# A change to a kernel

A Trainium2 kernel in raw Bass. Each change is traced through the code before it is run; then its result is given, and at the end why.

## The inputs

From the reference program:

~~~python
kernel_name = 'mk_adj_preln_d1_adj_128_a03a24'
_drawn_inputs = setup_inputs
def setup_inputs(seed: int = 0):
    np.random.seed(seed)
    _w = jnp.asarray
    def _rec_inputs():
        import jax
        import jax.numpy as jnp
        _gk = jax.random.key(seed)
        x = -0.000929 + 1 * jax.random.normal(jax.random.fold_in(_gk, 1), (8192, 128), jnp.float32)
        _a = jax.random.bernoulli(jax.random.fold_in(_gk, 2), 0.000976562, (8192, 8192))
        _a = jnp.logical_or(_a, jnp.eye(8192, dtype=bool))
        _af = _a.astype(jnp.float32)
        _af = _af * jax.random.uniform(jax.random.fold_in(_gk, 3), (8192, 8192), jnp.float32, 0.05, 1e+09)
        adj = _af
        return x, adj
    x, adj = _rec_inputs()
    def _L0_gnn_setup():
        import jax, jax.numpy as jnp
        import numpy as np
        N, F_IN, F_OUT, H = (8192, 128, 128, 4)
        NEG = -1000000000.0
        key = jax.random.key(seed)
        k1, k2, k3, k4, k5 = jax.random.split(key, 5)
        x = jax.random.normal(k1, (N, F_IN), dtype=jnp.float32)
        edge = jax.random.uniform(k2, (N, N)) < 0.05
        mask = jnp.where(edge, 0.0, NEG).astype(jnp.float32)
        def xavier(k, shape, fan_in, fan_out):
            lim = float(np.sqrt(6.0 / (fan_in + fan_out)))
            return jax.random.uniform(k, shape, minval=-lim, maxval=lim, dtype=jnp.float32)
        W = xavier(k3, (H, F_IN, F_OUT), F_IN, F_OUT)
        a_src = xavier(k4, (H, F_OUT), F_OUT, 1)
        a_tgt = xavier(k5, (H, F_OUT), F_OUT, 1)
        return {'x': x, 'mask': mask, 'W': W, 'a_src': a_src, 'a_tgt': a_tgt}
    _L0_gnn_all = _L0_gnn_setup()
    _L0_gnn_in = {k: v for k, v in _L0_gnn_all.items() if k in ('W', 'a_src', 'a_tgt', )}
    del _L0_gnn_all
    return {
        "x": x,
        "adj": adj,
        "L0_gnn_W": _L0_gnn_in["W"],
        "L0_gnn_a_src": _L0_gnn_in["a_src"],
        "L0_gnn_a_tgt": _L0_gnn_in["a_tgt"],
    }
def setup_inputs(seed=0):
    import zlib
    import numpy as np
    out = dict(_drawn_inputs(seed))
    spreads = {}
    factors = {}
    for name, (base, spread) in spreads.items():
        noise = np.random.default_rng([zlib.crc32(name.encode()), seed]).standard_normal(out[name].shape)
        drawn = base * np.exp(spread * noise) if base else spread * noise
        out[name] = jnp.asarray(drawn.astype(out[name].dtype))
    for name, factor in factors.items():
        out[name] = (out[name] * factor).astype(out[name].dtype)
    return out
~~~

## The kernel

This version passes the check below. Parts that the changes do not touch are left out, as marked.

~~~python
import math
from contextlib import ExitStack
import concourse.bass as bass
from concourse import mybir
P = 128
F32 = mybir.dt.float32
BF16 = mybir.dt.bfloat16
I32 = mybir.dt.int32
U32 = mybir.dt.uint32
ALU = mybir.AluOpType
ACT = mybir.ActivationFunctionType
AX = mybir.AxisListType
EPS = 1e-5
SLOPE = 0.2
KAPPA = 2.0 ** -5
GAP = 16.5 / KAPPA
UNDERFLOW = 105.0
ROUNDING = 2.0 ** -22
PART = 0.25
E_BIAS = -1.0 - 2.0 * math.log(2.0)
class Arena:
    def __init__(self, tensor, start=0):
        self.tensor, self.at = tensor, start
# ... lines 24 to 37 left out
def gat_kernel(nc, x, adj, W, a_src, a_tgt, out):
    N, F = x.shape
    H, _, O = W.shape
    NT = N // P
    CH = 8
    NC = NT // CH
    assert F == P and O == P and H * O == 512 and NT % (2 * CH) == 0
    with ExitStack() as ctx:
        def sb(name, shape, dt=F32):
            return ctx.enter_context(nc.sbuf_tensor(name, shape, dt))
# ... lines 48 to 56 left out
        c["arena"] = sb("arena", [P, 52200])
# ... lines 58 to 61 left out
        c["psum"] = [ctx.enter_context(nc.psum_tensor(f"ps{b}", [P, 1024], F32)) for b in range(4)]
        peaked_path(nc, ctx, c, W, a_src, a_tgt, dense_path(nc, ctx, c))
def peaked_path(nc, ctx, c, W, a_src, a_tgt, dense):
    N, F, H, O, NT = (c[k] for k in ("N", "F", "H", "O", "NT"))
    w_sb, wst, ident, ones, mean, rstd, nmr, flag = (
        c[k] for k in ("w_sb", "wst", "ident", "ones", "mean", "rstd", "nmr", "flag"))
    x_t, out_t, adj_r = (c[k] for k in ("x_t", "out_t", "adj_r"))
    NP = 4
    PT = NT // NP
    G = 8
    RT = NT // G
    RC = RT * P
    NQ = 3
    WIDE = NQ * P
    BODY = 3
    WIDTHS = [1] + [NQ] * 20 + [2, 1]
    STRIPS = len(WIDTHS)
    LOOP_END = BODY * 6
    RING = 12
    AHEAD = RING - G
    LEAD = 3
    FRONT = [(0, 0), (1, 0), (2, 0), (0, 1), (1, 1), (0, 2), (2, 1), (1, 2), (2, 2)]
# ... lines 84 to 86 left out
    LAST_SLOT = 8
    XT = NT // (RING - LAST_SLOT)
    QUAD = 4
    PAIRS = NT // 2
    EARLY = 3
    EARLY_TILES = EARLY * QUAD
    SUMS = [(k * QUAD, (k + 1) * QUAD) for k in range(EARLY + 1)] + [(k * RT, (k + 1) * RT) for k in range(2, G)]
    def sem(name):
        return ctx.enter_context(nc.semaphore(name))
    sums = nc.dram_tensor("sums", [N + P, F], F32).ap()
    sums_t = sums.rearrange("(t p) f -> p t f", p=P)
    sums_rows = sums.rearrange("(p t) f -> p (t f)", p=P)
    ZERO = (N + P) // P * F // 13
    A = Arena(c["arena"])
# ... lines 101 to 103 left out
    acc = A.take([RT * WIDE])
# ... lines 105 to 107 left out
    first = A.take([1])
    cert = A.take([BODY, NQ, G + 1])
    hist = A.take([NT, G + 1])
    cmx = A.take([BODY, NQ])
    in_range = A.take([BODY, NQ])
    junk = A.take([NQ, G])
    base = A.take([NQ])
    found = A.take([NQ])
    idx = A.take([BODY, NQ])
    same = A.take([NQ, P])
    later = A.take([NQ])
    target = A.take([BODY, NQ], U32)
    rows = A.take([BODY, NQ, F1])
    zero = rows.rearrange("p i q f -> p (i q f)")[:, 0:ZERO]
    small = A.take([4])
# ... lines 123 to 130 left out
    B = Arena(c["arena"], S0 + (RING - 1) * RT * WIDE)
    a_row = B.take([2, H, O])
    a_w = B.take([2, H, O])
    stats = B.take([NT, 6])
    assert B.at <= S0 + RING * RT * WIDE
    D = Arena(c["arena"], S0)
    agg = D.take([NT, F])
# ... lines 138 to 141 left out
    s1 = D.take([4, 2, O])
    assert D.at <= S0 + LAST_SLOT * RT * WIDE
    e, s2, x_rows = [], [], []
    for b in range(RING - LAST_SLOT):
        X = Arena(c["arena"], S0 + (LAST_SLOT + b) * RT * WIDE)
        if b < 2:
            e.append(X.take([2, H, O]))
        else:
            s2 += [X.take([2, 2, O]), X.take([2, 2, O])]
        x_rows.append(X.take([XT, O]))
# ... lines 152 to 154 left out
        if b == RING - LAST_SLOT - 1:
            X.at -= XT * O
            hot = X.take([EARLY_TILES * P])
        assert X.at <= S0 + (LAST_SLOT + b + 1) * RT * WIDE
    turned_ps = [c["psum"][b][:, :].rearrange("p (t i) -> p t i", i=P) for b in (0, 1, 3)]
    cells_ps = c["psum"][2]
    idx_ps = c["psum"][2][:, 0:NQ * P].rearrange("p (q i) -> p q i", i=P)
    sum_ps = c["psum"][2][:, 512:512 + NQ * F1].rearrange("p (q f) -> p q f", f=F1)
    v_ps = [c["psum"][b][:, :].rearrange("p (t h o) -> p t h o", t=2, h=H) for b in range(3)]
    agg_ps = [c["psum"][3][:, b * QUAD * P:(b + 1) * QUAD * P] for b in range(2)]
    norm_ps = c["psum"][2][:, 1024 - 2 * H:1024]
    bad_ps = agg_ps[0]
    m_last = v_ps[(PAIRS - 3) % 3][:, :, 0:2, :]
    s2_last = agg_ps[1][:, 0:2 * O].rearrange("p (t o) -> p t o", t=2)
    open_in = ident[:, :].bitcast(BF16)
# ... lines 170 to 175 left out
    s_ident = sem("ident_set")
# ... lines 177 to 184 left out
    f_in = [sem(f"slot{n}_landed") for n in range(RING)]
    f_end = [sem(f"last_strip{r}_landed") for r in range(G)]
    f_turn = sem("chunk_turned")
    f_exp = sem("chunk_exped")
    f_kept = sem("cert_kept")
    f_h = sem("h_tile")
    f_acc = sem("pieces_max")
    f_acc0 = sem("first_set_of_two_pieces_max")
    f_max = sem("substrip_max")
    f_mt = sem("maxima_turned")
    f_mx = sem("column_max")
    f_nb = sem("bias_ready")
    f_up = sem("place_in_range")
    f_hit = sem("ranges_hit")
    f_base = sem("range_found")
# ... lines 200 to 205 left out
    f_target = sem("target_rows")
    f_rows = sem("summands_ready")
    f_added = sem("summands_added")
    w_pool = sem("waited_gpsimd")
# ... lines 210 to 233 left out
    d_begin = sem("peaked_path_done")
    def number(g, i):
        return g * BODY + i
    def block_of(t):
        return [k for k, (t0, t1) in enumerate(SUMS) if t0 <= t < t1][0]
    def former_of(g, i):
        return (g, i - 1) if i else (g - 1, BODY - 1)
    def latter_of(g, i):
        return (g, i + 1) if i + 1 < BODY else (g + 1, 0)
    def known(g):
        return isinstance(g, int)
    def first_strip(g, i):
        return known(g) and number(g, i) == 0
    def last_strip(g, i):
        return known(g) and number(g, i) == STRIPS - 1
    def subs(g, i):
        return WIDTHS[number(g, i)] if known(g) else NQ
    def split(g, i):
        return subs(g, i) == NQ and (not known(g) or number(g, i) >= 2)
    def sets_to(g, i):
        return sum(WIDTHS[:number(g, i)]) if known(g) else number(g, i) * NQ - (NQ - WIDTHS[0])
    def strips_of(engine, body):
        for i in range(BODY):
            body(0, i)
        with engine.Fori(1, LOOP_END // BODY) as g:
            for i in range(BODY):
                body(g, i)
        for Q in range(LOOP_END, STRIPS):
            body(Q // BODY, Q % BODY)
    def slot(i, r):
        return (i * G + r) % RING
    def landed(g, i, r):
        return g * (16 * BODY * G // RING) + 16 * ((i * G + r) // RING + 1)
    def wait_landed(engine, g, i, r):
        if last_strip(g, i):
            engine.wait_ge(f_end[r], 16)
        else:
            engine.wait_ge(f_in[slot(i, r)], landed(g, i, r))
    def piece(g, i, r):
        nq = subs(g, i)
        if last_strip(g, i):
            return ring[:, slot(former_of(g, i)[1], r), RT * (WIDE - P):RT * WIDE].rearrange("p (t j) -> p t j", t=RT)
        return ring[:, slot(i, r), 0:RT * nq * P].rearrange("p (t j) -> p t j", t=RT)
    def acc_of(nq):
        return acc[:, 0:RT * nq * P].rearrange("p (t j) -> p t j", t=RT)
    def order(nq):
        if nq == 1:
            return [(r, 0) for r in range(G)]
        if nq == NQ:
            return FRONT + [(r, q) for r in range(LEAD, G) for q in range(nq)]
        return [(r, q) for q in range(nq) for r in range(LEAD)] + [(r, q) for r in range(LEAD, G) for q in range(nq)]
    def buffer_of(g, i, n):
        return ((sets_to(g, i) if known(g) else WIDTHS[0] - NQ) * G + n) % BUFFERS
    def at(g, i, n):
        return sets_to(g, i) * G + n
    def turned_before(g, i, r):
        old = r - AHEAD if r >= AHEAD else r - AHEAD + G
        prior = former_of(g, i) if r >= AHEAD else former_of(*former_of(g, i))
        last = max(n for n, (rr, _) in enumerate(order(subs(*prior))) if rr == old)
        return at(*prior, last + 1)
    def flag_of(engine):
        return engine.value_load(flag[0:1, 0:1], min_val=0, max_val=1)
    def h_of(w):
        return h[:, 2 * w:2 * w + 2, 0:F].unsqueeze(2).to_broadcast([P, 2, H, O])
    def added_before(engine, g, i):
        if not known(g) or number(g, i) > 1:
            engine.wait_ge(f_added, sets_to(*former_of(g, i)) * 16)
    def index_at(g, i):
        if known(g) and number(g, i) in SOON:
            return SOON[number(g, i)]
        nq = subs(g, i)
        return IDX_AT[nq], SUM_AT[nq], COPY_AT[nq]
    IDX_AT = {1: 1, 2: 5, 3: 8}
    SUM_AT = {1: 2, 2: 7, 3: 13}
    COPY_AT = {1: 2, 2: 8, 3: 15}
    SOON = {STRIPS - 3: (8, 10, 11)}
    NEXT_AT = {STRIPS - 3: NQ * G - 1, STRIPS - 2: 13}
    CHECKS = 18
    WARM = 15
    BUFFERS = 3
    OPENED = {0: 1, 1: 2, 2: 3}
    with nc.Block() as block:
        @block.sync
        def _(sp):
            def load_x():
                for i in range(NP):
                    sp.dma_start(h[:, i * PT:(i + 1) * PT, 0:F], x_t[:, i * PT:(i + 1) * PT, :]).then_inc(s_x[i], 16)
            def clear_sums():
                sp.wait_ge(s_zero, 1)
                sp.dma_start(sums_rows, zero.unsqueeze(1).to_broadcast([P, 13, ZERO])).then_inc(s_cleared, 16)
            def strip(g, i):
                nq, Q = subs(g, i), number(g, i)
                for r in range(G):
                    cols = bass.ds(sets_to(g, i) * P, nq * P)
                    if last_strip(g, i):
                        sp.dma_start(piece(g, i, r), adj_r[r, :, :, cols]).then_inc(f_end[r], 16)
                        continue
                    if not (known(g) and Q * G + r < RING):
                        sp.wait_ge(f_turn, turned_before(g, i, r))
                    elif slot(i, r) == RING - 1:
                        sp.wait_ge(s_set, 3)
                        sp.wait_ge(s_stat, 1)
                    sp.dma_start(piece(g, i, r), adj_r[r, :, :, cols]).then_inc(f_in[slot(i, r)], 16)
                if known(g) and Q == 0:
                    load_x()
                if known(g) and Q == 1:
                    clear_sums()
            strips_of(sp, strip)
            sp.wait_ge(f_turn, NT * G)
            sp.wait_ge(f_added, (NT - 1) * 16)
            for k, (t0, t1) in enumerate(SUMS):
                if k == EARLY:
                    sp.wait_ge(f_added, NT * 16)
                sp.dma_start(agg[:, t0:t1, :], sums_t[:, t0:t1, :]).then_inc(t_agg[k], 16)
                if t1 % XT == 0:
                    j = t1 // XT - 1
# ... lines 350 to 364 left out
        def _(pool):
# ... lines 366 to 368 left out
            pool.affine_select(ident[:, :], ones[:, :], pattern=[[-1, P]], compare_op=ALU.is_equal,
                               fill=0.0, base=0, channel_multiplier=1).then_inc(s_ident, 1)
            pool.iota(place, [[1, RT], [RT, P]], 0, 0, allow_small_or_imprecise_dtypes=True)
            pool.iota(range_at, [[RC, G]], 0, 0, allow_small_or_imprecise_dtypes=True)
            pool.iota(first, [[0, 1]], -P // 2, 1, allow_small_or_imprecise_dtypes=True)
# ... lines 374 to 377 left out
            def former(g, i):
                nq, Q = subs(g, i), number(g, i)
                if not last_strip(g, i):
                    pool.wait_ge(f_exp, at(g, i, nq * G) + BUFFERS)
                    pool.tensor_copy(hist[:, bass.ds(sets_to(g, i), nq), :], cert[:, i, 0:nq, :]).then_inc(f_kept, 1)
                pool.wait_ge(f_rows, Q + 1)
                pool.wait_ge(f_target, Q + 1)
                for q in range(nq):
                    if not (first_strip(g, i) and q == 0):
                        pool.wait_ge(f_added, (sets_to(g, i) + q) * 16)
                    if last_strip(g, i):
                        for k in range(EARLY):
                            pool.wait_ge(t_agg[k], 16)
                    pool.sem_inc(w_pool, 1)
                    pool.indirect_dma_start(sums, bass.IndirectOffsetOnAxis(target[:, i, q:q + 1], 0), rows[:, i, q, 0:F],
                                            None, compute_op=ALU.add).then_inc(f_added, 16)
            def strip(g, i):
                if last_strip(g, i):
                    pool.wait_ge(f_turn, sets_to(*former_of(g, i)) * G)
                    pool.iota(row_at, [[1, EARLY_TILES * P]], 0, 0, allow_small_or_imprecise_dtypes=True).then_inc(t_at, 1)
                if not first_strip(g, i):
                    former(*former_of(g, i))
            pool.wait_ge(s_cleared, 16)
            strips_of(pool, strip)
            former((STRIPS - 1) // BODY, (STRIPS - 1) % BODY)
            for w in range(PAIRS - 1):
                pool.wait_ge(t_m, w + 1)
                if w >= 4:
                    pool.wait_ge(t_s1, w - 3)
                pool.tensor_tensor(s2[w % 4], m[:, w % 4, :, 0:2, :], m[:, w % 4, :, 2:4, :], ALU.add).then_inc(t_s2, 1)
                pool.wait_ge(t_s2, w + 1)
                if w >= 4:
                    pool.wait_ge(t_o, w - 3)
                pool.tensor_tensor(s1[:, w % 4], s2[w % 4][:, :, 0, :], s2[w % 4][:, :, 1, :], ALU.add).then_inc(t_s1, 1)
        @block.tensor
        def _(pe):
            def turn_maxima(g, i, q):
                nq, s = subs(g, i), sets_to(g, i) + q
                pe.wait_ge(f_max, s + 1)
                if not (first_strip(g, i) and q == 0):
                    pe.wait_ge(f_up, s)
                if q == 0 and known(g) and number(g, i) == 1:
                    pe.wait_ge(s_set, 2)
                if q == 0 and (not known(g) or number(g, i) >= 2):
                    pe.wait_ge(f_rows, number(g, i) - 1)
                if q == 0 and known(g) and number(g, i) == 2:
                    pe.wait_ge(g_m, 1)
                for u in range(RT):
                    mm = pe.transpose(cells_ps[:, u * P:(u + 1) * P], acc_of(nq)[:, u, q * P:(q + 1) * P], ident[:, :])
                mm.then_inc(f_mt, 1)
            def turn_idx(g, i):
                pe.wait_ge(f_idx, number(g, i) + 1)
                for q in range(subs(g, i)):
                    mm = pe.transpose(idx_ps[:, q, :], idx[:, i, q:q + 1].to_broadcast([P, P]), ident[:, :])
                mm.then_inc(f_idt, 1)
            def sum_same(g, i):
                Q = number(g, i)
                pe.wait_ge(f_same, Q + 1)
                if first_strip(g, i):
                    pe.wait_ge(f_h, NT)
                    pe.wait_ge(g_w, 1)
                    pe.matmul(norm_ps, ones[:, :], wsq[:, :], start=True, stop=True).then_inc(g_n, 1)
                else:
                    pe.wait_ge(f_rows, Q)
                for q in range(subs(g, i)):
                    mm = pe.matmul(sum_ps[:, q, :], same[:, q, :],
                                   h[:, bass.ds(sets_to(g, i) + q, 1), :].rearrange("p t f -> p (t f)"),
                                   start=True, stop=True)
                mm.then_inc(f_sum, 1)
            def turn_chunk(g, i, n):
                nq = subs(g, i)
                r, q = order(nq)[n]
                pe.wait_ge(f_exp, at(g, i, n) + 1)
                if q == 0:
                    wait_landed(pe, g, i, r)
                for m in range(RT):
                    mm = pe.transpose(turned_ps[buffer_of(g, i, n)][:, m, :], piece(g, i, r)[:, m, q * P:(q + 1) * P], ident[:, :])
                mm.then_inc(f_turn, 1)
            def strip(g, i):
                nq, Q = subs(g, i), number(g, i)
                if not known(g) or Q not in [S + 1 for S in NEXT_AT]:
                    turn_maxima(g, i, 0)
                for n in range(nq * G):
                    if n % LEAD == LEAD - 1 and n // LEAD + 1 < nq:
                        turn_maxima(g, i, n // LEAD + 1)
                    turn_chunk(g, i, n)
                    if first_strip(g, i) and n == 1:
                        spread_rows()
                    if not first_strip(g, i):
                        if n == index_at(g, i)[0]:
                            pe.wait_ge(f_up, sets_to(g, i) + nq)
                            turn_idx(*former_of(g, i))
                        if n == index_at(g, i)[1]:
                            sum_same(*former_of(g, i))
                    if known(g) and Q in NEXT_AT and n == NEXT_AT[Q]:
                        turn_maxima(*latter_of(g, i), 0)
            def last_sums(k):
                pe.wait_ge(t_hot, 1)
                if k >= 2:
                    pe.wait_ge(t_stage, k - 1)
                pe.matmul(agg_ps[k % 2], h[:, NT - 1, 0:F], hot[:, k * QUAD * P:(k + 1) * QUAD * P], start=True, stop=True)
            def add_sums(k):
                pe.wait_ge(t_agg[k], 16)
                for u in range(QUAD):
                    mm = pe.matmul(agg_ps[k % 2][:, u * P:(u + 1) * P], agg[:, k * QUAD + u, :], ident[:, :], start=False,
                                   stop=True, skip_group_check=True)
                mm.then_inc(t_turn, 1)
            def turn_sums(k):
                pe.wait_ge(t_agg[block_of(k * QUAD)], 16)
                pe.wait_ge(t_stage, k - 1)
                for u in range(QUAD):
                    mm = pe.transpose(agg_ps[k % 2][:, u * P:(u + 1) * P], agg[:, k * QUAD + u, :], ident[:, :])
                mm.then_inc(t_turn, 1)
            def project(w):
                k = w * 2 // QUAD
                pe.wait_ge(t_stage, k + 1)
                if w % 3 == 2:
                    pe.wait_ge(t_fd, w // 3 + 1)
                else:
                    pe.wait_ge(t_fa, w // 3 * 2 + w % 3 + 1)
                for i in range(2):
                    at = (w * 2 + i) % QUAD * P
                    mm = pe.matmul(v_ps[w % 3][:, i], stage[:, k % 2, at:at + P], w_part, start=False, stop=True,
                                   skip_group_check=True)
                    if w == PAIRS - 1 and i == 0:
                        mm.then_inc(t_p, 1)
                mm.then_inc(t_p, 1)
            def open_banks(b):
                for i in range(2):
                    mm = pe.matmul(v_ps[b][:, i], open_in[:, 0:P], open_in[:, 0:1].to_broadcast([P, H * O]),
                                   start=True, stop=True)
                mm.then_inc(t_open, 1)
            def spread_rows():
                pe.wait_ge(f_up, 1)
                pe.wait_ge(s_a, 32)
                for k in range(2):
                    mm = pe.matmul(a_ps[:, k], ones[0:1, :], a_row[0:1, k], start=True, stop=True)
                mm.then_inc(s_spread, 1)
# ... lines 516 to 519 left out
            open_banks(0)
            turn_idx((STRIPS - 1) // BODY, (STRIPS - 1) % BODY)
            open_banks(1)
            sum_same((STRIPS - 1) // BODY, (STRIPS - 1) % BODY)
            last_sums(0)
            pe.wait_ge(f_rows, STRIPS)
            open_banks(2)
            for n in range(WARM):
# ... lines 528 to 550 left out
        def _(act):
            def strip(g, i):
                nq, Q = subs(g, i), number(g, i)
                seen = set()
                for n, (r, q) in enumerate(order(nq)):
                    if q not in seen:
                        seen.add(q)
                        act.wait_ge(f_nb, sets_to(g, i) + q + 1)
                    act.wait_ge(f_turn, at(g, i, n) + 1)
                    turned = turned_ps[buffer_of(g, i, n)]
                    act.activation(turned, turned, ACT.Exp, scale=KAPPA, bias=cert[:, i, q, G:G + 1],
                                   accum_out=cert[:, i, q, r:r + 1]).then_inc(f_exp, 1)
                    if not first_strip(g, i) and n == index_at(g, i)[2]:
                        copy_sum(*former_of(g, i))
                if first_strip(g, i):
                    layer_norm()
            def layer_norm():
                act.wait_ge(s_stat, 3)
                act.activation(half[:, :], var[:, :], ACT.Sqrt).then_inc(s_sqrt, 1)
                act.wait_ge(s_stat, 5)
                with act.Fori(0, NT) as t:
                    tile = h[:, bass.ds(t, 1), 0:F].rearrange("p t f -> p (t f)")
                    act.activation(tile, tile, ACT.Relu, scale=rstd[:, bass.ds(t, 1)],
                                   bias=nmr[:, bass.ds(t, 1)]).then_inc(f_h, 1)
            def copy_sum(g, i):
                nq = subs(g, i)
                act.wait_ge(f_sum, number(g, i) + 1)
                if first_strip(g, i):
                    act.wait_ge(s_cleared, 16)
                added_before(act, g, i)
                act.copy(rows[:, i, 0:nq, :], sum_ps[:, 0:nq, :]).then_inc(f_rows, 1)
            def stage_sums(k):
                act.wait_ge(t_turn, k + 1)
                if k >= 2:
                    act.wait_ge(t_p, (k - 1) * QUAD // 2)
                act.copy(stage[:, k % 2, :], agg_ps[k % 2]).then_inc(t_stage, 1)
            def fill(w):
                act.wait_ge(t_open, OPENED[w % 3])
                if w >= 3:
                    act.wait_ge(t_m, w - 2)
                act.activation(v_ps[w % 3], h_of(w), ACT.Relu, scale=PART, bias=part).then_inc(t_fa, 1)
# ... lines 592 to 601 left out
            fill(0)
            copy_sum((STRIPS - 1) // BODY, (STRIPS - 1) % BODY)
            fill(1)
            stage_sums(0)
            stage_sums(1)
            for w in range(PAIRS):
                act.wait_ge(t_p, w + 1)
                if w >= 2:
                    act.wait_ge(t_m, w - 1)
                if w == PAIRS - 1:
                    for i in range(2):
                        act.wait_ge(t_p, w + 1 + i)
# ... lines 614 to 616 left out
                k = w * 2 // QUAD + 2
                if (w + 2) % 3 != 2 and 3 <= w + 2 < PAIRS:
                    fill(w + 2)
                if w % 2 == 1 and k < NT // QUAD:
# ... lines 621 to 627 left out
        def _(dve):
            def piece_max(g, i, r):
                nq, Q = subs(g, i), number(g, i)
                if r == 1:
                    cols = slice(P if split(g, i) else 0, nq * P)
                    wait_landed(dve, g, i, 0)
                    wait_landed(dve, g, i, 1)
                    dve.tensor_tensor(acc_of(nq)[:, :, cols], piece(g, i, 0)[:, :, cols], piece(g, i, 1)[:, :, cols],
                                      ALU.max).then_inc(f_acc, 1)
                else:
                    wait_landed(dve, g, i, r)
                    if r == 2 and split(g, i):
                        dve.wait_ge(f_acc0, Q - 1)
                    dve.wait_ge(f_acc, Q * (G - 2) + r - 1)
                    dve.tensor_tensor(acc_of(nq), acc_of(nq), piece(g, i, r), ALU.max).then_inc(f_acc, 1)
            def first_set_max(g, i):
                nq = subs(g, i)
                wait_landed(dve, g, i, 0)
                wait_landed(dve, g, i, 1)
                dve.tensor_tensor(acc_of(nq)[:, :, 0:P], piece(g, i, 0)[:, :, 0:P], piece(g, i, 1)[:, :, 0:P],
                                  ALU.max).then_inc(f_acc0, 1)
            def last_max(g, i, q):
                nq, Q = subs(g, i), number(g, i)
                cols = slice(q * P, (q + 1) * P)
                if q == 0:
                    wait_landed(dve, g, i, G - 1)
                    dve.wait_ge(f_acc, (Q + 1) * (G - 2))
                dve.tensor_tensor(acc_of(nq)[:, :, cols], acc_of(nq)[:, :, cols], piece(g, i, G - 1)[:, :, cols],
                                  ALU.max).then_inc(f_max, 1)
            def column_max(g, i, q):
                Q = number(g, i)
                s = sets_to(g, i) + q
                dve.wait_ge(f_mt, s + 1)
                dve.tensor_reduce(cmx[:, i, q:q + 1], cells_ps[:, :], AX.X, ALU.max).then_inc(f_mx, 1)
                if q == 0:
                    dve.wait_ge(f_kept, Q + 1)
                dve.wait_ge(f_mx, s + 1)
                dve.tensor_scalar(cert[:, i, q, G:G + 1], cmx[:, i, q:q + 1], -KAPPA, None, ALU.mult).then_inc(f_nb, 1)
                dve.scalar_tensor_tensor(cells_ps[:, :], cells_ps[:, :], cmx[:, i, q:q + 1], place,
                                         ALU.is_equal, ALU.mult, accum_out=in_range[:, i, q:q + 1]).then_inc(f_up, 1)
            def find_rows(g, i):
                nq, Q = subs(g, i), number(g, i)
                dve.wait_ge(f_exp, at(g, i, nq * G) + BUFFERS)
                dve.scalar_tensor_tensor(junk[:, 0:nq, :], cert[:, i, 0:nq, 0:G], 0.5,
                                         range_at.unsqueeze(1).to_broadcast([P, nq, G]),
                                         ALU.is_ge, ALU.mult).then_inc(f_hit, 1)
                dve.wait_ge(f_hit, Q + 1)
                dve.tensor_reduce(base[:, 0:nq], junk[:, 0:nq, :], AX.X, ALU.add).then_inc(f_base, 1)
                dve.wait_ge(f_base, Q + 1)
                dve.wait_ge(f_up, sets_to(g, i) + nq)
                dve.tensor_tensor(found[:, 0:nq], base[:, 0:nq], in_range[:, i, 0:nq], ALU.add).then_inc(f_found, 1)
                dve.wait_ge(f_found, Q + 1)
                dve.tensor_scalar(idx[:, i, 0:nq], found[:, 0:nq], N - 1.0, None, ALU.min).then_inc(f_idx, 1)
            def find_same(g, i):
                nq, Q = subs(g, i), number(g, i)
                dve.wait_ge(f_idt, Q + 1)
                if not first_strip(g, i):
                    dve.wait_ge(f_sum, Q)
                dve.tensor_tensor(same[:, 0:nq, :], idx_ps[:, 0:nq, :],
                                  idx[:, i, 0:nq].unsqueeze(2).to_broadcast([P, nq, P]), ALU.is_equal).then_inc(f_same, 1)
            def find_target(g, i):
                nq, Q = subs(g, i), number(g, i)
                dve.wait_ge(f_rows, Q + 1)
                if first_strip(g, i):
                    dve.wait_ge(g_n, 1)
                    dve.tensor_reduce(small[:, 2:3], norm_ps, AX.X, ALU.max).then_inc(g_m, 1)
                dve.tensor_scalar(later[:, 0:nq], rows[:, i, 0:nq, F], first, dummy, ALU.is_ge, ALU.mult).then_inc(f_later, 1)
                added_before(dve, g, i)
                dve.wait_ge(f_later, Q + 1)
                dve.tensor_tensor(target[:, i, 0:nq], later[:, 0:nq], idx[:, i, 0:nq], ALU.max).then_inc(f_target, 1)
# ... lines 698 to 713 left out
                dve.tensor_tensor(var, var, half, ALU.add).then_inc(s_stat, 1)
                dve.wait_ge(s_const, 1)
                dve.wait_ge(s_weight, 1)
                dve.tensor_scalar(first, h[:, 0, F:F1], 2.5, None, ALU.mult).then_inc(s_first, 1)
                dve.wait_ge(s_w, 16)
                dve.wait_ge(s_spread, 1)
                for k in range(2):
                    ins = dve.tensor_tensor(a_w[:, k], w_sb[:, :, :], a_ps[:, k], ALU.mult)
                ins.then_inc(s_set, 1)
                dve.wait_ge(s_set, 2)
                dve.tensor_reduce(wst[:, :].rearrange("p (k h) -> p k h", k=2), a_w, AX.X, ALU.add).then_inc(s_set, 1)
                dve.wait_ge(s_set, 3)
                dve.tensor_tensor(wsq, wst[:, :], wst[:, :], ALU.mult).then_inc(g_w, 1)
                dve.wait_ge(s_sqrt, 1)
                dve.reciprocal(rstd[:, :], half).then_inc(s_stat, 1)
                dve.wait_ge(s_stat, 4)
                dve.scalar_tensor_tensor(nmr[:, :], mean[:, :], -1.0, rstd[:, :], ALU.mult, ALU.mult).then_inc(s_stat, 1)
                dve.wait_ge(s_first, 1)
            def strip(g, i):
                nq = subs(g, i)
                after, before = latter_of(g, i), former_of(g, i)
                last_max(g, i, 0)
                for q in range(nq):
                    if q + 1 < nq:
                        last_max(g, i, q + 1)
                    if q == nq - 1 and not first_strip(g, i) and not last_strip(g, i):
                        find_rows(*before)
                    if q == nq - 1 and not last_strip(g, i) and split(*after):
                        first_set_max(*after)
                    column_max(g, i, q)
                    if last_strip(g, i):
                        find_rows(*before)
                if first_strip(g, i):
                    layer_norm()
                soon = known(g) and number(g, i) in SOON
                if not last_strip(g, i) and nq == NQ or first_strip(g, i):
                    piece_max(*after, 1)
                    if not soon:
                        piece_max(*after, 2)
                if not first_strip(g, i):
                    find_same(*before)
                if not last_strip(g, i) and nq < NQ and not first_strip(g, i):
                    piece_max(*after, 1)
                    piece_max(*after, 2)
                if soon:
                    piece_max(*after, 2)
                if (soon or nq == 2) and not first_strip(g, i):
                    find_target(*before)
                if not last_strip(g, i):
                    piece_max(*after, 3)
                    piece_max(*after, 4)
                    piece_max(*after, 5)
                if not first_strip(g, i) and not soon and nq != 2:
                    find_target(*before)
                if not last_strip(g, i):
                    piece_max(*after, 6)
            def fill(w):
                dve.wait_ge(t_open, OPENED[w % 3])
                if w >= 3:
                    dve.wait_ge(t_m, w - 2)
                dve.tensor_scalar(v_ps[w % 3], h_of(w), PART, PART, ALU.mult, ALU.add).then_inc(t_fd, 1)
            def elu(w):
                dve.wait_ge(t_e, w + 1)
                if w >= 4:
                    dve.wait_ge(t_s2, w - 3)
                dve.scalar_tensor_tensor(m[:, w % 4], e[w % 2], PART, v_ps[w % 3],
                                         ALU.min, ALU.max).then_inc(t_m, 1)
            def last_elu():
                w = PAIRS - 1
                dve.wait_ge(t_s2, w - 3)
                dve.wait_ge(t_s2, w - 3)
                for i in range(2):
                    dve.wait_ge(t_e, w + 1 + i)
                    for half, heads in ((m_last[:, i], slice(0, 2)), (m[:, w % 4, i, 2:4], slice(2, 4))):
                        ins = dve.scalar_tensor_tensor(half, e[w % 2][:, i, heads], PART, v_ps[w % 3][:, i, heads],
                                                       ALU.min, ALU.max)
                    ins.then_inc(t_m, 1)
            def last_heads():
                w = PAIRS - 1
                dve.wait_ge(t_m, w + 2)
                dve.wait_ge(t_s1, w - 3)
                dve.wait_ge(t_stage, NT // QUAD)
                dve.tensor_tensor(s2_last, m_last[:, :, 0, :], m[:, w % 4, :, 2, :], ALU.add)
                dve.tensor_tensor(s2[w % 4][:, :, 1, :], m_last[:, :, 1, :], m[:, w % 4, :, 3, :], ALU.add).then_inc(t_h2, 1)
                dve.wait_ge(t_h2, 1)
                dve.wait_ge(t_o, w - 3)
                dve.tensor_tensor(s1[:, w % 4], s2_last, s2[w % 4][:, :, 1, :], ALU.add).then_inc(t_h1, 1)
            def finish(w):
                tiles = slice(2 * w, 2 * w + 2)
                if w < PAIRS - 1:
                    dve.wait_ge(t_s1, w + 1)
                else:
                    dve.wait_ge(t_h1, 1)
                dve.wait_ge(t_x[2 * w // XT], 16)
                dve.scalar_tensor_tensor(osb[:, tiles, :], s1[:, w % 4], -1.0, x_rows[2 * w // XT][:, 2 * w % XT:2 * w % XT + 2, :],
                                         ALU.add, ALU.add).then_inc(t_o, 1)
            dve.wait_ge(s_const, 1)
            for r in range(1, G - 1):
                piece_max(0, 0, r)
            strips_of(dve, strip)
            find_rows((STRIPS - 1) // BODY, (STRIPS - 1) % BODY)
            dve.wait_ge(t_at, 1)
            dve.wait_ge(f_idx, STRIPS)
            dve.tensor_scalar(hot, row_at, idx[:, (STRIPS - 1) % BODY, 0:1], None, ALU.is_equal).then_inc(t_hot, 1)
            dve.tensor_copy(hist[:, NT - 1:NT, :], cert[:, (STRIPS - 1) % BODY, 0:1, :]).then_inc(f_kept, 1)
            find_same((STRIPS - 1) // BODY, (STRIPS - 1) % BODY)
            find_target((STRIPS - 1) // BODY, (STRIPS - 1) % BODY)
            fill(2)
            dve.wait_ge(f_kept, STRIPS + BODY)
            lim, neg, nrm = small[:, 0:1], small[:, 1:2], small[:, 2:3]
            count = [0]
            def done(ins):
                ins.then_inc(g_d, 1)
                count[0] += 1
                dve.wait_ge(g_d, count[0])
            done(dve.tensor_reduce(tot, hist[:, :, 0:G], AX.X, ALU.add))
            done(dve.tensor_scalar(tot, tot, 1.0, None, ALU.not_equal))
            done(dve.tensor_scalar(half, nmr[:, :], 0.0, 0.0, ALU.mult, ALU.not_equal))
            done(dve.tensor_tensor(tot, tot, half, ALU.max))
            done(dve.tensor_reduce(bad[:, 1:2], tot, AX.X, ALU.max))
            done(dve.tensor_reduce(lim, hist[:, :, G], AX.X, ALU.max))
            done(dve.tensor_reduce(neg, hist[:, :, G], AX.X, ALU.min))
            done(dve.tensor_scalar(neg, neg, -1.0, None, ALU.mult))
            done(dve.tensor_tensor(lim, lim, neg, ALU.max))
            done(dve.tensor_scalar(lim, lim, -ROUNDING / KAPPA, GAP - UNDERFLOW, ALU.mult, ALU.add))
            done(dve.tensor_scalar(lim, lim, 0.0, None, ALU.max))
            done(dve.tensor_tensor(lim, lim, lim, ALU.mult))
            dve.wait_ge(g_m, 1)
            done(dve.tensor_scalar(nrm, nrm, 4.0 * F * 1.02, None, ALU.mult))
            done(dve.tensor_tensor(nrm, nrm, lim, ALU.is_lt))
            done(dve.tensor_scalar(bad[:, 2:3], nrm, -1.0, 1.0, ALU.mult, ALU.add))
            done(dve.tensor_tensor(bad[:, 0:1], bad[:, 1:2], bad[:, 2:3], ALU.max))
            finished = 0
            for w in range(PAIRS - 1):
                elu(w)
                if w % 3 == 2 and w + 3 < PAIRS:
                    fill(w + 3)
                until = w - 4 if w < PAIRS - 5 else w - 2 if w >= PAIRS - 3 else 2 * w - PAIRS + 2
                while finished <= until:
                    finish(finished)
                    finished += 1
            last_elu()
            last_heads()
            for w in range(finished, PAIRS):
                finish(w)
            dve.wait_ge(g_b, 1)
            done(dve.tensor_reduce(flag_f[0:1, 0:1], bad_ps[0:1, 0:P], AX.X, ALU.max))
            done(dve.tensor_copy(flag[:, :], flag_f[0:1, 0:1]))
            assert count[0] == CHECKS
            go = flag_of(dve)
            with dve.If(go > 0):
                dve.wait_ge(d_begin, 1)
                dense["vector"](dve)
def dense_path(nc, ctx, c):
    N, H, O, NT, CH, NC = (c[k] for k in ("N", "H", "O", "NT", "CH", "NC"))
    w_sb, wst, ident, rstd, nmr, x_t, out_t, adj_t = (
        c[k] for k in ("w_sb", "wst", "ident", "rstd", "nmr", "x_t", "out_t", "adj_t"))
    def sem(name):
        return ctx.enter_context(nc.semaphore(name))
    A = Arena(c["arena"])
    h = A.take([NT, P])
    big = A.take([H * NT * P])
# ... lines 876 to 923 left out
    COMB = 4
    FINAL = 4
    def dense_sync(sp):
        sp.dma_start(h, x_t).then_inc(d_h0, 16)
        sp.sem_inc(d_out, 16)
        with sp.Fori(0, NT) as j:
            with sp.Fori(0, NC // 2) as c:
                for b in range(2):
                    n = j * NC + c * 2 + b
                    sp.wait_ge(d_turn, n + 1)
                    sp.dma_start(nat[b].rearrange("p (c j) -> p c j", c=CH),
                                 adj_t[:, bass.ds((c * 2 + b) * CH, CH), bass.ds(j * P, P)]).then_inc(d_nat[b], 16)
        with sp.Fori(0, NT) as t:
            sp.wait_ge(d_fin, t + 1)
            sp.dma_start(xrow, x_t[:, t, :]).then_inc(d_x, 16)
            with sp.Fori(0, NC // 2) as g:
                for b in range(2):
                    n = t * NC + g * 2 + b + S1
                    sp.wait_ge(d_turn, n + 1)
                    sp.dma_start(nat[b], adj_t[:, t, bass.ds((g * 2 + b) * CH * P, CH * P)]).then_inc(d_nat[b], 16)
            sp.wait_ge(d_fin, t + 2)
            sp.dma_start(out_t[:, t, :], fin).then_inc(d_out, 16)
        sp.wait_ge(d_out, (NT + 1) * 16)
    def dense_tensor(pe):
        def turn_h(k):
            pe.wait_ge(d_hc, k + 1)
            pe.transpose(pH, hc, ident[:, :]).then_inc(d_hps, 1)
            pe.wait_ge(d_hT, k + 1)
        def spread_src():
            for hd in range(H):
                mm = pe.matmul(pW[:, hd, :], w_bc[:, hd, :], hT, start=True, stop=True, skip_group_check=True)
            return mm
        def turn_adj(n, b, cycle):
            pe.wait_ge(d_nat[b], (cycle + 1) * 16)
            pe.wait_ge(d_z, n + 1)
            for c in range(CH):
                mm = pe.transpose(pT[b][:, c, :], nat[b][:, c * P:(c + 1) * P], ident[:, :])
            mm.then_inc(d_turn, 1)
# ... lines 962 to 992 left out
        def copy_h(k, t):
            act.copy(hc, h[:, t, :]).then_inc(d_hc, 1)
            act.wait_ge(d_hps, k + 1)
            act.copy(hT, pH).then_inc(d_hT, 1)
            act.wait_ge(d_small, k + 1)
# ... lines 998 to 1025 left out
        def scores(n, src, tgt, T):
            dve.wait_ge(d_zfree, n + 1)
            dve.tensor_tensor(z[:, :, :, :], src, tgt, ALU.add).then_inc(d_u, 1)
            dve.wait_ge(d_u, n + 1)
            dve.scalar_tensor_tensor(z[:, :, :, :], z[:, :, :, :], SLOPE, z[:, :, :, :],
                                     ALU.mult, ALU.max).then_inc(d_l, 1)
            dve.wait_ge(d_l, n + 1)
            dve.wait_ge(d_turn, n + 3)
            dve.tensor_tensor(z[:, :, :, :], z[:, :, :, :],
                              T[:, :, :].rearrange("p (g c) i -> p g c i", g=1).to_broadcast([P, H, CH, P]),
                              ALU.add).then_inc(d_z, 1)
            dve.wait_ge(d_z, n + 3)
# ... lines 1038 to 1109 left out
_INS = ["x", "adj", "L0_gnn_W", "L0_gnn_a_src", "L0_gnn_a_tgt"]
def kernel(**inputs):
# ... lines 1112 to 1116 left out
    for name in _INS:
        a = np.ascontiguousarray(inputs[name])
        arrays[f"in_{name}"] = a
        args.append(nc.dram_tensor(f"in_{name}", a.shape, mybir.dt.from_np(a.dtype), kind="ExternalInput").ap())
    shape = inputs["x"].shape
    args.append(nc.dram_tensor("out", shape, F32, kind="ExternalOutput").ap())
# ... lines 1123 to 1126 left out
~~~

## The check

Each version is built for the chip and then run in the instruction-level simulator with its race detector on. The run must end, and the outputs must be finite and agree with the reference within bounds. A version can fail by a data race, a semaphore race, a deadlock, NaN or inf, wrong values, a read of memory that it has not written, or a refusal by the build. The simulator fills memory that was never written with NaN and refuses most reads of bytes that still belong to an earlier tile.

## Change 1, to the kernel above

~~~diff
--- before.py
+++ after.py
@@ -275,13 +275,14 @@
             return ring[:, slot(former_of(g, i)[1], r), RT * (WIDE - P):RT * WIDE].rearrange("p (t j) -> p t j", t=RT)
         return ring[:, slot(i, r), 0:RT * nq * P].rearrange("p (t j) -> p t j", t=RT)
     def acc_of(nq):
-        return acc[:, 0:RT * nq * P].rearrange("p (t j) -> p t j", t=RT)
+        start = RT * 2 * P if nq == 1 else 0
+        return acc[:, start:start + RT * nq * P].rearrange("p (t j) -> p t j", t=RT)
     def order(nq):
         if nq == 1:
             return [(r, 0) for r in range(G)]
         if nq == NQ:
             return FRONT + [(r, q) for r in range(LEAD, G) for q in range(nq)]
-        return [(r, q) for q in range(nq) for r in range(LEAD)] + [(r, q) for r in range(LEAD, G) for q in range(nq)]
+        return [(r, q) for q in range(nq) for r in range(G)]
     def buffer_of(g, i, n):
         return ((sets_to(g, i) if known(g) else WIDTHS[0] - NQ) * G + n) % BUFFERS
     def at(g, i, n):
@@ -303,11 +304,12 @@
             return SOON[number(g, i)]
         nq = subs(g, i)
         return IDX_AT[nq], SUM_AT[nq], COPY_AT[nq]
-    IDX_AT = {1: 1, 2: 5, 3: 8}
-    SUM_AT = {1: 2, 2: 7, 3: 13}
-    COPY_AT = {1: 2, 2: 8, 3: 15}
+    IDX_AT = {1: 2, 2: 2, 3: 8}
+    SUM_AT = {1: 3, 2: 3, 3: 13}
+    COPY_AT = {1: 2, 2: 4, 3: 15}
+    SECOND = 6
     SOON = {STRIPS - 3: (8, 10, 11)}
-    NEXT_AT = {STRIPS - 3: NQ * G - 1, STRIPS - 2: 13}
+    NEXT_AT = {STRIPS - 3: NQ * G - 1, STRIPS - 2: 15}
     CHECKS = 18
     WARM = 15
     BUFFERS = 3
@@ -321,13 +323,19 @@
             def clear_sums():
                 sp.wait_ge(s_zero, 1)
                 sp.dma_start(sums_rows, zero.unsqueeze(1).to_broadcast([P, 13, ZERO])).then_inc(s_cleared, 16)
+            def load_last(g, i, r):
+                cols = bass.ds(sets_to(g, i) * P, P)
+                sp.dma_start(piece(g, i, r), adj_r[r, :, :, cols]).then_inc(f_end[r], 16)
             def strip(g, i):
                 nq, Q = subs(g, i), number(g, i)
-                for r in range(G):
+                for r in range(AHEAD if last_strip(g, i) else 0, G):
                     cols = bass.ds(sets_to(g, i) * P, nq * P)
                     if last_strip(g, i):
-                        sp.dma_start(piece(g, i, r), adj_r[r, :, :, cols]).then_inc(f_end[r], 16)
+                        load_last(g, i, r)
                         continue
+                    if r == AHEAD and known(g) and Q == STRIPS - 2:
+                        for rr in range(AHEAD):
+                            load_last(*latter_of(g, i), rr)
                     if not (known(g) and Q * G + r < RING):
                         sp.wait_ge(f_turn, turned_before(g, i, r))
                     elif slot(i, r) == RING - 1:
@@ -420,6 +428,8 @@
                     pe.wait_ge(s_set, 2)
                 if q == 0 and (not known(g) or number(g, i) >= 2):
                     pe.wait_ge(f_rows, number(g, i) - 1)
+                if q == 1 and nq == 2:
+                    pe.wait_ge(f_rows, number(g, i))
                 if q == 0 and known(g) and number(g, i) == 2:
                     pe.wait_ge(g_m, 1)
                 for u in range(RT):
@@ -458,14 +468,16 @@
                 if not known(g) or Q not in [S + 1 for S in NEXT_AT]:
                     turn_maxima(g, i, 0)
                 for n in range(nq * G):
-                    if n % LEAD == LEAD - 1 and n // LEAD + 1 < nq:
+                    if nq == NQ and n % LEAD == LEAD - 1 and n // LEAD + 1 < nq:
                         turn_maxima(g, i, n // LEAD + 1)
+                    if nq == 2 and n == SECOND:
+                        turn_maxima(g, i, 1)
                     turn_chunk(g, i, n)
                     if first_strip(g, i) and n == 1:
                         spread_rows()
                     if not first_strip(g, i):
                         if n == index_at(g, i)[0]:
-                            pe.wait_ge(f_up, sets_to(g, i) + nq)
+                            pe.wait_ge(f_up, sets_to(g, i) + (nq if nq == NQ else 1))
                             turn_idx(*former_of(g, i))
                         if n == index_at(g, i)[1]:
                             sum_same(*former_of(g, i))
@@ -729,8 +741,24 @@
                 dve.wait_ge(s_stat, 4)
                 dve.scalar_tensor_tensor(nmr[:, :], mean[:, :], -1.0, rstd[:, :], ALU.mult, ALU.mult).then_inc(s_stat, 1)
                 dve.wait_ge(s_first, 1)
+            def strip_of_two(g, i):
+                after, before = latter_of(g, i), former_of(g, i)
+                last_max(g, i, 0)
+                last_max(g, i, 1)
+                column_max(g, i, 0)
+                find_rows(*before)
+                find_same(*before)
+                piece_max(*after, 1)
+                piece_max(*after, 2)
+                find_target(*before)
+                column_max(g, i, 1)
+                for r in range(3, G - 1):
+                    piece_max(*after, r)
             def strip(g, i):
                 nq = subs(g, i)
+                if nq == 2:
+                    strip_of_two(g, i)
+                    return
                 after, before = latter_of(g, i), former_of(g, i)
                 last_max(g, i, 0)
                 for q in range(nq):
@@ -752,18 +780,15 @@
                         piece_max(*after, 2)
                 if not first_strip(g, i):
                     find_same(*before)
-                if not last_strip(g, i) and nq < NQ and not first_strip(g, i):
-                    piece_max(*after, 1)
+                if soon:
                     piece_max(*after, 2)
                 if soon:
-                    piece_max(*after, 2)
-                if (soon or nq == 2) and not first_strip(g, i):
                     find_target(*before)
                 if not last_strip(g, i):
                     piece_max(*after, 3)
                     piece_max(*after, 4)
                     piece_max(*after, 5)
-                if not first_strip(g, i) and not soon and nq != 2:
+                if not first_strip(g, i) and not soon:
                     find_target(*before)
                 if not last_strip(g, i):
                     piece_max(*after, 6)
@@ -843,18 +868,16 @@
             done(dve.tensor_tensor(nrm, nrm, lim, ALU.is_lt))
             done(dve.tensor_scalar(bad[:, 2:3], nrm, -1.0, 1.0, ALU.mult, ALU.add))
             done(dve.tensor_tensor(bad[:, 0:1], bad[:, 1:2], bad[:, 2:3], ALU.max))
-            finished = 0
             for w in range(PAIRS - 1):
                 elu(w)
                 if w % 3 == 2 and w + 3 < PAIRS:
                     fill(w + 3)
-                until = w - 4 if w < PAIRS - 5 else w - 2 if w >= PAIRS - 3 else 2 * w - PAIRS + 2
-                while finished <= until:
-                    finish(finished)
-                    finished += 1
+                if w >= 4:
+                    finish(w - 4)
             last_elu()
+            finish(PAIRS - 5)
             last_heads()
-            for w in range(finished, PAIRS):
+            for w in range(PAIRS - 4, PAIRS):
                 finish(w)
             dve.wait_ge(g_b, 1)
             done(dve.tensor_reduce(flag_f[0:1, 0:1], bad_ps[0:1, 0:P], AX.X, ALU.max))
~~~

### Trace

1. The diff, in order.
 - `acc_of(1)` moves to floats 2048..3071 of `acc`. `order(2)` becomes all of q=0, then all of q=1.
 - `IDX_AT`, `SUM_AT` and `COPY_AT` change for widths 1 and 2, `SECOND = 6` is new, and `NEXT_AT` of strip 21 becomes 15.
 - SP issues the last strip's pieces 0..3 inside strip 21 (`f_end`).
 - PE gains an `f_rows` wait in `turn_maxima`, moves `turn_maxima(21,1)` to n=6, and weakens one `f_up` wait.
 - DVE gets `strip_of_two`, and the generic branches for width 2 go.
 - The tail reorders `finish` (`t_o`, `t_s1`, s1, s2).

2. Numbers. `WIDTHS` has 23 entries: strip 0 has width 1, strips 1..20 width 3, strip 21 width 2, strip 22 width 1. `sets_to` is 58, 61 and 63 for strips 20, 21 and 22. Strips 18..22 are unrolled, so `known` holds there. `f_exp` waits use an offset of BUFFERS=3, so `turn_chunk` n needs exp n-3 finished.

3. `acc_of`. RT*2*P = 2048 and RT*WIDE = 3072, so the width-1 view ends exactly at the end. Can strip 22's maxima overwrite something PE still reads? Strip 21 occupies 0..2047, which is disjoint. Strip 20 used everything, but DVE passed `dve.wait_ge(f_mt, s + 1)` at 61 in `column_max(20,2)` before any later piece. In strip 0, the next strip's full-width write still follows `column_max(0,0)` and its `f_mt` wait. This closes.

4. Early loads. Strip 21 sits in slots 0..7 at floats 0..2047. `piece(22, r)` uses `slot(0,r)=r` at 2048..3071, so the two do not overlap. Who held those bytes before? Slots 0..3 held strip 19's pieces 4..7. At `r == AHEAD` SP has already passed strip 21's waits for r=0..3, where `turned_before` gives `old = r + 4` of strip 19. Those transposes need earlier exps, which need `f_nb` and so `f_max`; the DVE reads of these pieces are therefore also over. (Piece 7 is read per column by `last_max`, and its latest chunk needs the exps of q=2 under way.) Is that last claim exact? Piece 7's latest chunk is n=23, requiring exp 20, the q=2 chunk of piece 6, hence `f_nb` of q=2. It holds.
 Pieces 4..7 of strip 22 follow strip 21's waits on strip 20's pieces 0..3. Each piece is issued once: 0..3 through `load_last(*latter_of(g, i), rr)`, 4..7 through the shortened range. Each `f_end[r]` gets one increment of 16.

5. `order(2)`. Piece r is first touched at q=0, and `turn_chunk` calls `wait_landed` there. ACT waits for `f_nb` 62 at n=0 and 63 at n=8. No later `turned_before` has strip 21 as prior, since strip 22 loads without it. This closes.

6. PE in strip 21. `turn_maxima(21,0)` comes at n=23 of strip 20, is skipped at the start of strip 21, and waits for `f_rows` 20. At n=2 PE waits for `f_up` 61+1=62. Is 62 enough, now that q=1 is not awaited? The only cells in `psum[2]` at that time are q=0's, and `column_max(21,0)` increments `f_up` to 62 after its last access. `turn_idx(20)` then overwrites safely. `sum_same(20)` at n=3 waits for `f_same` 21.
 At n=6 `turn_maxima(21,1)` overwrites both banks. The new `pe.wait_ge(f_rows, number(g, i))` is 21: strip 20's sums have been copied by ACT, and that copy follows `f_sum`, which follows `f_same`, so the DVE read of `idx_ps` is over as well. The PSUM bank question closes on this line.

7. Does strip 21 cycle? DVE: `last_max` 0 and 1, `column_max(21,0)`, `find_rows(20)`, `find_same(20)`, strip 22's maxima 1 and 2, `find_target(20)`, `column_max(21,1)`.
 - `find_rows(20)` needs all strip 20 exps; PE has issued chunk 23 before `turn_maxima(21,0)`.
 - `find_same(20)` needs `f_idt` from PE n=2, whose prior chunks need only strip 20 exps.
 - `find_target(20)` needs `f_rows` 21, given by ACT after exp n=4. Exp 4 needs `f_nb` 62 and chunk 4, both before PE's block at n=6.
 - `piece_max(22,1)` needs `f_end[0]` and `f_end[1]`, issued by SP before its waits for piece 4.
 - `column_max(21,1)` gets `f_mt` 63 from n=6; exp 8 then gets `f_nb` 63.
 There is no cycle.

8. PE in strip 22. `turn_maxima(22,0)` is issued at n=15 of strip 21, its last chunk, and awaits `f_max` 64 and `f_up` 63. DVE reaches `last_max(22,0)` after maxima 3..6, with `f_acc` at 23*6=138: six increments for strip 22 (1, 2, then `range(3, G - 1)`). After n=2 PE waits for `f_up` 64 and `f_idx` 22. DVE runs `column_max(22,0)`, then `find_rows(21)`, whose sixteen exps are already fed. Chunk 3 needs only exp 0, and ACT stops for `f_sum` 22 after exp 2, so PE reaches `sum_same(21)`. This closes.

9. Counters in the generic DVE `strip`. Strip 20 still runs maxima 1, then 2 after `find_same(19)`, then 3..6. Strip 22 still reaches `find_target(21)`, since it is not `soon`. The cert guard at strip 21, `f_kept` 22, is awaited at q=0 and also covers q=1; cert index 0 last belonged to strip 18, whose copy that count includes.

10. Tail. For w=4..62 `finish(w - 4)` covers 0..58, then comes 59, then 60..63: each once, in order. Could fewer early finishes starve Pool? Pool's s1 for w waits for `t_o` w-3, that is finish(w-4). Before `finish(59)`, Pool's s1 for 59 needs `t_o` 56, long reached. `last_elu` needs `t_s2` 60, with 59 finishes already issued. `last_heads` needs `t_o` 60, and `finish(PAIRS - 5)` supplies the sixtieth just ahead. `finish(62)` needs s1 for 62, which needs `t_o` 59.

11. Do the removed finishes take ordering with them? `last_elu` still waits for `t_s2` 60 before writing `m` slot 3, and ACT's last exp waits for `t_m` 62, ordering `m_last` after `elu(61)`. `last_heads` waits for `t_s1` 60 before reusing s2 and s1 slot 3, and `t_o` 60 protects s1. The sync lines that drain `osb` are partly left out, but the order of `t_o` increments is unchanged.

12. Weighing. No fault followed from a step. The riskiest new access is `turn_maxima(21,1)` over the cells that hold strip 20's indices and sums; the new wait on `f_rows` 21 closes it. Next is the early load into slots 0..3, closed by strip 21's own `f_turn` waits. What remains is hidden use of `acc` or of the tail by unprinted lines. The forecast is that the version passes.

Verdict before the run: it passes the check (chance of passing: 88 in 100).

### Result

The version passed the check. It also gave the right result on a Trainium2 chip.

## Why change 1 passed

A near version failed with a data race:

~~~text
RaceCondition: Single-core race (core 0)
READ(arena) without proper synchronization with prior op WRITE(arena) which is DVE instruction #626, but this READ is only synchronized with DVE instructions through #624.
Prior Instruction I-6523 : DVE TensorTensor wait:S[pieces_max]>=133 out=[dt.float32@arena_set+45120:[[52200, 128], [1, 1024]]] in=[dt.float32@arena_set+45120:[[52200, 128], [1, 1024]], dt.float32@arena_set+16448:[[52200, 128], [1, 1024]]] op=AluOpType.max  update:S[pieces_max]++1
[cut]
~~~

From that version to this one:

~~~diff
--- before.py
+++ after.py
@@ -276,5 +276,6 @@
         return ring[:, slot(i, r), 0:RT * nq * P].rearrange("p (t j) -> p t j", t=RT)
     def acc_of(nq):
-        return acc[:, 0:RT * nq * P].rearrange("p (t j) -> p t j", t=RT)
+        start = RT * 2 * P if nq == 1 else 0
+        return acc[:, start:start + RT * nq * P].rearrange("p (t j) -> p t j", t=RT)
     def order(nq):
         if nq == 1:
@@ -875,6 +876,7 @@
                     finish(w - 4)
             last_elu()
+            finish(PAIRS - 5)
             last_heads()
-            for w in range(PAIRS - 5, PAIRS):
+            for w in range(PAIRS - 4, PAIRS):
                 finish(w)
             dve.wait_ge(g_b, 1)
~~~

The easiest place to break is `acc`. In `strip_of_two`, DVE issues `piece_max(*after, 1)` and `piece_max(*after, 2)` for strip 22 before `column_max(g, i, 1)`, whose `f_mt` wait of 63 is what shows that PE has read strip 21's second set. These writes therefore precede any proof of that read. `start = RT * 2 * P if nq == 1 else 0` keeps them apart: strip 21 fills floats 0 to 2047, strip 22 floats 2048 to 3071.

The near version lacked that offset, so strip 22 wrote floats 0 to 1023. The message's write waits for `pieces_max>=133`, which is 22*6+1, the r=2 maximum of strip 22, with 1024 floats out. Its reader is cut; likely it is PE's `turn_maxima(21, 1)`, which reads floats 128 to 255 of each 256 and for u 0 to 3 lies inside that write. PE's `f_rows` wait of 21 orders it only behind `find_same(20)`, two DVE instructions earlier, matching #624 against #626.

The rule is in the code and the message: floats of a buffer that another engine reads may be rewritten only after a wait covering their last reader.

The second hunk matters too, though not run alone: with 27 finishes issued, `last_heads` would wait for `t_o` 28, which only a later `finish(27)` on the same queue could give.

The trace in hindsight. The forecast was right. Step 3 decided it: "Strip 21 occupies 0..2047, which is disjoint".

Step 10 is false in its numbers. `PAIRS` is NT//2 = 32, not 64. "w=4..62" is w=4..30, "covers 0..58" is 0..26, then 27, then 28..31; "needs `t_o` 60" is 28, and "59 finishes already issued" is 27.

Step 11 repeats it: "`t_s2` 60" is 28, "`t_m` 62" is 30, "`elu(61)`" is `elu(29)`, "`t_s1` 60" is 28. The `t_o` 60 that protects s1 is 28 too. The ordering argument survives these corrections.

Step 1 has a slip: `COPY_AT` does not change for width 1, where it stays 2; only its width-2 entry changes, from 8 to 4. Step 8 uses the right value.

Step 2's offset of 3 rested on increments in left-out lines; step 11 left the `osb` drain open. The result settles both doubts, and step 12's about unprinted uses of `acc`, for this version.

To carry over. When a change moves the next strip's first writes ahead of the wait that covers the current strip's last read, compare the float ranges of the two views of the shared buffer. When finishing steps are reordered on one queue, count the increments issued before each wait there.
